# A change to a kernel

A Trainium2 kernel in raw Bass. Each change is traced through the code before it is run; then its result is given, and at the end why.

## The inputs

From the reference program:

~~~python
kernel_name = 'mk_flamingo_gated_d2_seqx_r4_6d6212'
~~~

The reference program's inputs, by name, type and shape:

~~~text
x: float32 [32, 100, 256]
ctx_1024: float32 [32, 361, 256]
g_xattn: float32 [2]
g_ffn: float32 [2]
L0_xattn_Wq: float32 [256, 256]
L0_xattn_bq: float32 [256]
L0_xattn_Wk: float32 [256, 256]
L0_xattn_bk: float32 [256]
L0_xattn_Wv: float32 [256, 256]
L0_xattn_bv: float32 [256]
L0_xattn_Wo: float32 [256, 256]
L0_xattn_bo: float32 [256]
L0_ffn_gru_w_ih: float32 [3072, 256]
L0_ffn_gru_w_hh: float32 [3072, 1024]
L0_ffn_expr_w: float32 [1024, 256]
L0_ffn_ctx_w: float32 [1024, 256]
L0_ffn_ctx_b: float32 [1024]
L0_ffn_gate_w: float32 [8, 512, 256]
L0_ffn_up_w: float32 [8, 512, 256]
L0_ffn_down_w: float32 [8, 256, 512]
L0_ffn_shared_gate_w: float32 [512, 256]
L0_ffn_shared_up_w: float32 [512, 256]
L0_ffn_shared_down_w: float32 [256, 512]
L1_ffn_router_w: float32 [256, 8]
L1_ffn_w1: float32 [8, 256, 1024]
L1_ffn_b1: float32 [8, 1024]
L1_ffn_w2: float32 [8, 1024, 256]
L1_ffn_b2: float32 [8, 256]
~~~

## The kernel

This version passes the check below. Parts that the changes do not touch are left out, as marked.

~~~python
from contextlib import ExitStack
from dataclasses import dataclass
import concourse.bass as bass
from concourse import mybir
F32 = mybir.dt.float32
F16 = mybir.dt.float16
I32 = mybir.dt.int32
U32 = mybir.dt.uint32
ALU = mybir.AluOpType
ACT = mybir.ActivationFunctionType
AX = mybir.AxisListType
P = 128
B, S, DIM = 32, 100, 256
KV, KC = 361, 121
KVP = 3 * KC
KLAST = KV - 2 * KC
KT = DIM // P
HEADS, HD = 16, 16
HG = HEADS // 4
LN_EPS = 1e-5
class Chain:
    def __init__(self, engine, semaphore, start=0):
        self.engine, self.semaphore, self.value = engine, semaphore, start
    def step(self, instruction):
        self.value = self.value + 1
        instruction.then_inc(self.semaphore, 1)
        self.engine.wait_ge(self.semaphore, self.value)
    def together(self, *instructions):
        for instruction in instructions:
            instruction.then_inc(self.semaphore, 1)
        self.value = self.value + len(instructions)
        self.engine.wait_ge(self.semaphore, self.value)
def repeat(engine, count, turn_of):
    turn_of(0)
    with engine.Fori(1, count) as i:
        turn_of(i)
# ... lines 37 to 43 stand in the diff
        stats = ctx.enter_context(nc.sbuf_tensor(f"stats_{stage}", [S, GROUP, 6], F32))
        mean_var = ctx.enter_context(nc.sbuf_tensor(f"mean_var_{stage}", [S, GROUP, 2], F32))
        stats_done = ctx.enter_context(nc.semaphore(f"stats_done_{stage}"))
# ... lines 47 to 52 stand in the diff
            def _(sp):
                for g in range(B // GROUP):
                    some = slice(g * GROUP, (g + 1) * GROUP)
# ... lines 56 to 61 stand in the diff
                on_gpsimd(pool)
        @block.vector
        def _(dve):
            for g in range(B // GROUP):
                if source is not None:
                    dve.wait_ge(rows_in[g], 16)
                for u in range(GROUP):
                    nc.vector.bn_stats(stats[:, u, :], rows[:, GROUP * g + u, :]).then_inc(stats_done, 1)
                dve.wait_ge(taken, 2 * g)
                for u in range(GROUP):
                    dve.wait_ge(stats_done, GROUP * g + u + 1)
                    nc.vector.bn_aggr(mean_var[:, u, :], stats[:, u, :]).then_inc(aggregated, 1)
                dve.wait_ge(aggregated, GROUP * g + GROUP)
                group = slice(GROUP * g, GROUP * g + GROUP)
                nc.vector.tensor_copy(mean[:, group], mean_var[:, :, 0]).then_inc(taken, 1)
                nc.vector.tensor_scalar(rstd[:, group], mean_var[:, :, 1], LN_EPS, None, ALU.add).then_inc(taken, 1)
            dve.wait_ge(taken, 2 * (B // GROUP) - 1)
            dve.wait_ge(root_ready, 1)
            nc.vector.reciprocal(rstd, rstd).then_inc(aggregated, 1)
            dve.wait_ge(aggregated, B + 1)
        @block.scalar
        def _(act):
            act.wait_ge(taken, 2 * (B // GROUP))
            nc.scalar.activation(rstd, rstd, ACT.Sqrt).then_inc(root_ready, 1)
def normalize(nc, out, rows, mean, rstd, b):
    return nc.vector.tensor_scalar(out, rows, mean[:, bass.ds(b, 1)], rstd[:, bass.ds(b, 1)], ALU.subtract, ALU.mult)
def normalized_rows_out(nc, rows, mean, rstd, h_rows, hT, ident):
    AT_ONCE = 4
    with ExitStack() as ctx:
        h = [ctx.enter_context(nc.sbuf_tensor(f"h{u}", [S, DIM], F32)) for u in range(AT_ONCE)]
        turned = [ctx.enter_context(nc.psum_tensor(f"turned{u}", [P, 512], F32)) for u in range(AT_ONCE)]
# ... lines 93 to 96 left out
        block = ctx.enter_context(nc.Block())
        @block.vector
        def _(dve):
            def turn_of(i):
                for u in range(AT_ONCE):
                    b = AT_ONCE * i + u
                    dve.wait_ge(h_stored[u], 16 * i)
                    reused(dve, h_turned, i, u, AT_ONCE)
                    normalize(nc, h[u][:], rows[:, bass.ds(b, 1), :].rearrange("p a n -> p (a n)"), mean, rstd, b).then_inc(h_ready, 1)
            repeat(dve, B // AT_ONCE, turn_of)
        @block.tensor
        def _(pe):
            def turn_of(i):
                for u in range(AT_ONCE):
                    b = AT_ONCE * i + u
                    pe.wait_ge(h_ready, b + 1)
                    reused(pe, hT_ready, i, u, AT_ONCE)
                    for k in range(KT):
                        last = nc.tensor.transpose(turned[u][:, k * S:(k + 1) * S], h[u][:, k * P:(k + 1) * P], ident[0:S, 0:S])
                    last.then_inc(h_turned, 1)
            repeat(pe, B // AT_ONCE, turn_of)
        @block.scalar
        def _(act):
            def turn_of(i):
                for u in range(AT_ONCE):
                    b = AT_ONCE * i + u
                    act.wait_ge(h_turned, b + 1)
                    nc.scalar.copy(hT[:, :, :, bass.ds(b, 1)].rearrange("p k s a -> p k (s a)"),
                                   turned[u][:, 0:KT * S].rearrange("p (k s) -> p k s", k=KT)).then_inc(hT_ready, 1)
            repeat(act, B // AT_ONCE, turn_of)
            act.wait_ge(hT_ready, B)
        @block.sync
        def _(sp):
            def turn_of(i):
                for u in range(AT_ONCE):
                    b = AT_ONCE * i + u
                    sp.wait_ge(h_ready, b + 1)
                    sp.dma_start(h_rows[bass.ds(b, 1)].rearrange("a s d -> (a s) d"), h[u][:]).then_inc(h_stored[u], 16)
            repeat(sp, B // AT_ONCE, turn_of)
            for u in range(AT_ONCE):
                sp.wait_ge(h_stored[u], 16 * (B // AT_ONCE))
def constants(nc, pool, filled, ident, one_row):
    nc.gpsimd.memset(ident[:, :], 0.0).then_inc(filled, 1)
    nc.gpsimd.memset(one_row[:, :], 1.0).then_inc(filled, 1)
    pool.wait_ge(filled, 2)
# ... lines 142 to 147 stand in the diff
        turn_of(2 * i - 1, 1, False, False)
        turn_of(2 * i, 0, False, False)
    turn_of(count - 1, (count - 1) % 2, False, True)
def at_least(engine, semaphore, value):
    if not isinstance(value, int) or value > 0:
        engine.wait_ge(semaphore, value)
def attention_weights(nc, ctx, wqT, wkT, bqk, wvT, bv, woT, bo, head_mask, g_xattn):
    def sb(name, shape):
        return ctx.enter_context(nc.sbuf_tensor("att_" + name, shape, F32))
    tiles = [sb(name, [P, KT, DIM]) for name in ("wq", "wk", "wv", "wo")]
    tiles += [sb("bq_bk", [P, 2, KT]), sb("head_mask", [P, 2]), sb("bv_all", [P, DIM]), sb("bo_gated", [P, DIM]),
              sb("gate", [P, 2])]
    sources = [wqT, wkT, wvT, woT, bqk, head_mask] + [row.partition_broadcast(P) for row in (bv, bo, g_xattn)]
    return tiles, sources
def attention(nc, rows, mean, rstd, ctxT, weights, weights_in, x1, ident,
              whh, whhT, whh_in, to_clear, cleared_rows):
    with ExitStack() as ctx:
        def sb(name, shape, dt=F32):
            return ctx.enter_context(nc.sbuf_tensor("att_" + name, shape, dt))
        def ps(name):
            return ctx.enter_context(nc.psum_tensor("att_" + name, [P, 512], F32))
        def sem(name):
            return ctx.enter_context(nc.semaphore("att_" + name))
# ... lines 171 to 211 left out
        block = ctx.enter_context(nc.Block())
# ... lines 213 to 219 left out
        def _(sp):
            def turn_of(i):
                for u in range(2):
                    b = 2 * i + u
                    if not isinstance(i, int):
                        sp.wait_ge(v_ready, 3 * (b - 1))
                    sp.dma_start(c_in[u][:], ctxT[bass.ds(b, 1)].rearrange("a p k n -> (a p) k n")).then_inc(ctx_arrived[u], 16)
            repeat(sp, B // 2, turn_of)
# ... lines 228 to 312 left out
        def _(dve):
            def normalized(b):
                at_least(dve, xnT_psum, b)
                normalize(nc, xn[:], rows_of(b), mean, rstd, b).then_inc(xn_ready, 1)
# ... lines 317 to 376 left out
        def _(pe):
            def turn_x(b):
                pe.wait_ge(xn_ready, b + 1)
                for k in range(KT):
                    done = nc.tensor.transpose(misc[:, k * S:(k + 1) * S], xn[:, k * P:(k + 1) * P], ident[0:S, 0:S])
# ... lines 382 to 408 left out
            def turn_probs(b, h):
                pe.wait_ge(p_ready, HEADS * b + h + 1)
                at_least(pe, odd_ready if h % 2 else even_ready, HEADS // 2 * b + h // 2)
                for m in range(3):
                    done = nc.tensor.transpose(turned[h % 2][0:KC, m * S:(m + 1) * S], probs[h % KEPT][:, m * KC:(m + 1) * KC], ident[0:S, 0:S])
# ... lines 414 to 426 left out
            def turn_back(b):
                pe.wait_ge(att_ready, b + 1)
                for c in range(HG):
                    done = nc.tensor.transpose(misc[0:S, c * P:(c + 1) * P], att[:, c, :], ident[:, :])
                done.then_inc(back_psum, 1)
            def turn_attn(b):
                pe.wait_ge(attn_ready, b + 1)
                for k in range(KT):
                    done = nc.tensor.transpose(misc[:, 256 + k * S:256 + (k + 1) * S],
                                               attn[:].rearrange("p h d -> p (h d)")[:, k * P:(k + 1) * P], ident[0:S, 0:S])
# ... lines 437 to 542 left out
        rows = a.shape[1]
# ... lines 544 to 549 left out
    at, rows = place_of(n)
# ... lines 551 to 553 left out
def gru(nc, whh, whh_in, wihT, hT, wcT, ctx_b, weT, states, stat, ident, last, room, shared_w, shared_sources):
    with ExitStack() as ctx:
        def sb(name, shape, dt=F32):
            return ctx.enter_context(nc.sbuf_tensor("gru_" + name, shape, dt))
        def ps(name):
            return ctx.enter_context(nc.psum_tensor("gru_" + name, [P, 512], F32))
        def sem(name):
            return ctx.enter_context(nc.semaphore("gru_" + name))
# ... lines 562 to 575 left out
        ps_e = [ps("ps_e0"), ps("ps_e1")]
# ... lines 577 to 585 left out
        with ExitStack() as first:
# ... lines 587 to 590 left out
            def _(sp):
                sp.dma_start(wc, wcT).then_inc(small_in, 16)
                for q in range(4):
                    sp.dma_start(cb[32 * q:32 * q + 32, :], ctx_b[q * GQ:(q + 1) * GQ].partition_broadcast(32)).then_inc(small_in, 16)
                sp.dma_start(wih[:], wihT).then_inc(inputs_in, 16)
                sp.dma_start(we[:], weT).then_inc(inputs_in, 16)
                sp.wait_ge(small_in, 5 * 16)
                sp.wait_ge(inputs_in, 2 * 16)
                for tile, source in shared_sources:
                    sp.dma_start(tile, source).then_inc(last.shared_in, 16)
            @block.vector
            def _(dve):
                nc.vector.tensor_reduce(x_mean[:], hT[:].rearrange("p k s b -> p k b s"), AX.X, ALU.add).then_inc(dve_own, 1)
                dve.wait_ge(dve_own, 1)
                nc.vector.tensor_scalar(x_mean[:], x_mean[:], 1.0 / S, None, ALU.mult).then_inc(mean_ready, 1)
                dve.wait_ge(small_in, 5 * 16)
                dve.wait_ge(h0_psum, 1)
                nc.vector.tensor_tensor(h[0][:], ps_n[:, 0:GQ], cb, ALU.add).then_inc(h_ready, 1)
                dve.wait_ge(h_ready, 1)
            @block.tensor
            def _(pe):
                pe.wait_ge(small_in, 5 * 16)
                pe.wait_ge(mean_ready, 1)
                for q in range(4):
                    for k in range(KT):
                        last = nc.tensor.matmul(ps_n[32 * q:32 * q + 32, 0:GQ], x_mean[:, k, :], wc[:, k, q * GQ:(q + 1) * GQ],
                                                start=(k == 0), stop=(k == KT - 1))
                last.then_inc(h0_psum, 1)
        block = ctx.enter_context(nc.Block())
# ... lines 620 to 626 left out
        def _(sp):
            def turn_of(it):
                for j in range(STEPS):
                    u = (j + 1) % 2
                    sp.wait_ge(h_ready, STEPS * it + j + 2)
                    sp.dma_start(states[bass.ds(it, 1), j].rearrange("a b (q n) -> (a q) b n", q=4), h[u][:]).then_inc(stored[u], 16)
                for u in range(2):
                    sp.wait_ge(stored[u], 16 * 2 * it + 32)
                sp.wait_ge(prod_ready, 4 * it)
                sp.dma_start(routed.rearrange("p e d -> p (e d)"),
                             states[bass.ds(it, 1)].rearrange("a j b n -> (a j b) n")).then_inc(routed_in, 16)
            repeat(sp, TILES, turn_of)
        @block.gpsimd
        def _(pool):
            def take_inputs(it, u):
                nc.gpsimd.tensor_copy(xt[u], hT[:, :, bass.ds(STEPS * it, STEPS), :]).then_inc(xt_ready, 1)
            def steps(it, u):
                for j in range(STEPS):
                    pool.wait_ge(stateT_ready[0], STEPS * it + j + 1)
                    if j == 0 and u is not None:
# ... lines 647 to 686 left out
        def _(act):
            def turn_of(it):
                for j in range(STEPS):
# ... lines 690 to 692 left out
                    if j >= 2:
                        act.wait_ge(e_done, STEPS * it + 2 * (j - 1))
                        at_least(act, prod_ready, 4 * (it - 1) + 1)
                        nc.scalar.copy(expr.rearrange("p e d -> p (e d)")[:, (j - 2) * 512:(j - 1) * 512], ps_e[j - 2][:, :]).then_inc(e_copied, 1)
# ... lines 697 to 703 left out
        def _(pe):
            pe.wait_ge(whh_in, 16 * GC)
            def steps(it, u):
                pe.wait_ge(xt_ready, it + 1)
                for j in range(STEPS):
# ... lines 709 to 720 left out
                    for half in range(2):
                        nc.tensor.transpose(ps_t[half][:, 0:P], h[j % 2][:, half * P:(half + 1) * P], ident[:, :]).then_inc(turned, 1)
                    if j % 2 == 0:
                        pe.wait_ge(e_copied, 2 * it)
                    for k in range(KT):
                        last = nc.tensor.matmul(ps_e[j // 2][:, (j % 2) * GQ:(j % 2 + 1) * GQ], xt[u][:, k, :, :].rearrange("p j b -> p (j b)"),
# ... lines 727 to 753 left out
def mixture_stage(nc, last, stat, weight, slot, tile_expert, iota_e, below, ones, ident, g_ffn, gate, hT, shared_w, experts_w,
            guT, dnT, h_rows, h_all, spare, moe_in, moe_out):
    with ExitStack() as ctx:
        def sb(name, shape, dt=F32):
            return ctx.enter_context(nc.sbuf_tensor("mix_" + name, shape, dt))
        def ps(name):
            return ctx.enter_context(nc.psum_tensor("mix_" + name, [P, 512], F32))
        def sem(name):
            return ctx.enter_context(nc.semaphore("mix_" + name))
# ... lines 763 to 806 left out
        ps_r, ps_x, ps_m, ps_y = ps("ps_r"), ps("ps_x"), ps("ps_m"), ps("ps_y")
# ... lines 808 to 810 left out
        ps_t = [ps_y, ps_m]
# ... lines 812 to 814 left out
        own, filled = sem("own"), sem("filled")
# ... lines 816 to 827 left out
        block = ctx.enter_context(nc.Block())
# ... lines 829 to 891 left out
        def _(act):
# ... lines 893 to 935 left out
            def take_y(n, u, first):
# ... lines 937 to 939 left out
                nc.scalar.copy(y[u], ps_y[:, 0:DIM]).then_inc(y_ready, 1)
# ... lines 941 to 967 left out
        def routing_steps(dve):
            v = nc.vector
            chain = Chain(dve, own)
# ... lines 971 to 1162 left out
        def _(pe):
# ... lines 1164 to 1200 left out
            def turn_x(n, u, count):
                pe.wait_ge(xs_in[u], count)
                if not isinstance(n, int) or n > 0:
                    pe.wait_ge(xT_ready, n)
                for k in range(KT):
                    done = nc.tensor.transpose(ps_x[:, k * P:(k + 1) * P], xs[u][:, k * P:(k + 1) * P], ident[:, :])
                done.then_inc(x_turned, 1)
            def up(psum, half, e, u):
                for k in range(KT):
                    done = nc.tensor.matmul(psum[:, :], xT[u][:, k, :],
# ... lines 1211 to 1213 left out
            def turn_mid(n, u):
                pe.wait_ge(mid_ready, n + 1)
                for c in range(FC):
                    done = nc.tensor.transpose(ps_m[:, c * P:(c + 1) * P], mid[u][:, c * P:(c + 1) * P], ident[:, :])
                done.then_inc(m_turned, 1)
            def down(n, e):
                pe.wait_ge(midT_ready, n + 1)
                for c in range(FC):
                    done = nc.tensor.matmul(ps_y[:, 0:DIM], midT[:, c, :],
# ... lines 1223 to 1257 left out
def combine(nc, moe_out, x1, weight, slot, gate, x2):
    with ExitStack() as ctx:
        def sb(name, shape, dt=F32):
            return ctx.enter_context(nc.sbuf_tensor("mix_" + name, shape, dt))
        def sem(name):
            return ctx.enter_context(nc.semaphore("mix_" + name))
# ... lines 1264 to 1270 left out
        own, x2_ready = sem("combine_own"), sem("x2_ready")
        x2_stored = [sem(f"x2_stored{u}") for u in range(2)]
        block = ctx.enter_context(nc.Block())
# ... lines 1274 to 1277 left out
        def _(sp):
            for g in range(GROUPS):
                u = g % 2
                if g >= 2:
                    sp.wait_ge(x2_stored[u], 16 * STEPS * (g // 2))
                sp.dma_start(shared[u][:], shared_rows[g]).then_inc(rows_in[u], 16)
                for j in range(STEPS):
                    sp.dma_start(x[u][32 * j:32 * j + 32], group_of(x1, g, j)).then_inc(rows_in[u], 16)
        @block.gpsimd
        def _(pool):
            for it in range(TILES):
                g, t = divmod(it, N)
                if g >= 2:
                    pool.wait_ge(x2_ready, it - 2 * N + 1)
                for k in range(2):
                    nc.gpsimd.indirect_dma_start(pair[g % 2][k][:, t, :], None, moe_out,
                                                 bass.IndirectOffsetOnAxis(ap=slot[:, it, k:k + 1], axis=0)).then_inc(pair_in[it % (2 * N)], 16)
        @block.vector
        def _(dve):
            chain = Chain(dve, own)
            for it in range(TILES):
                g, t = divmod(it, N)
                u = g % 2
                if t == 0:
                    dve.wait_ge(rows_in[u], 16 * (STEPS + 1) * (g // 2 + 1))
                dve.wait_ge(pair_in[it % (2 * N)], 32 * (it // (2 * N) + 1))
                for k in range(2):
                    chain.step(nc.vector.scalar_tensor_tensor(shared[u][:, t, :], pair[u][k][:, t, :], weight[:, it, k:k + 1],
                                                              shared[u][:, t, :], ALU.mult, ALU.add))
                nc.vector.scalar_tensor_tensor(x[u][:, t, :], shared[u][:, t, :], gate[:, 0:1], x[u][:, t, :],
                                               ALU.mult, ALU.add).then_inc(x2_ready, 1)
        @block.scalar
        def _(act):
            for g in range(GROUPS):
                u = g % 2
                act.wait_ge(x2_ready, N * g + N)
                for j in range(STEPS):
                    act.dma_start(group_of(x2, g, j), x[u][32 * j:32 * j + 32]).then_inc(x2_stored[u], 16)
            for u in range(2):
                act.wait_ge(x2_stored[u], 16 * STEPS * len(range(u, GROUPS, 2)))
BANDS = 4
BAND = -(-KV // BANDS)
LAST_BAND = KV - (BANDS - 1) * BAND
SKEW = 2
DSTEPS = S + SKEW * (BANDS - 1)
# ... lines 1323 to 1325 left out
def distances(nc, rows, mean, rstd, ctxT, table, ones, ident):
    AT_ONCE = 4
    with ExitStack() as ctx:
        def sb(name, shape, dt=F32):
            return ctx.enter_context(nc.sbuf_tensor("dist_" + name, shape, dt))
        def sem(name):
            return ctx.enter_context(nc.semaphore("dist_" + name))
# ... lines 1333 to 1339 left out
        ps_x = [ctx.enter_context(nc.psum_tensor(f"d_ps_x{u}", [P, 512], F32)) for u in range(AT_ONCE)]
        ps_d = [ctx.enter_context(nc.psum_tensor(f"d_ps_d{u}", [P, 512], F32)) for u in range(AT_ONCE)]
# ... lines 1342 to 1346 left out
        block = ctx.enter_context(nc.Block())
# ... lines 1348 to 1368 left out
        def _(pool):
            def turn_of(i):
                for u in range(AT_ONCE):
                    pool.wait_ge(ctx_in[u], 16 * i + 16)
                    reused(pool, summed, i, u, AT_ONCE)
                    nc.gpsimd.tensor_tensor(square[u][:], c_in[u][:, :, 0:KV], c_in[u][:, :, 0:KV], ALU.mult).then_inc(squared, 1)
            turn_of(0)
            nc.gpsimd.memset(table[:, 0:SKEW * (BANDS - 1), :], FAR).then_inc(cleared, 1)
            nc.gpsimd.memset(table[:, S:DSTEPS, :], FAR).then_inc(cleared, 1)
            nc.gpsimd.memset(table[:, SKEW * (BANDS - 1):S, LAST_BAND:BAND], FAR).then_inc(cleared, 1)
            with pool.Fori(1, B // AT_ONCE) as i:
                turn_of(i)
        @block.vector
        def _(dve):
            def turn_of(i):
                for u in range(AT_ONCE):
# ... lines 1385 to 1387 left out
                    normalize(nc, xn[u][:], rows[:, bass.ds(b, 1), :].rearrange("p a n -> p (a n)"), mean, rstd, b).then_inc(xn_ready, 1)
# ... lines 1389 to 1400 left out
        def _(act):
            def turn_of(i):
                for u in range(AT_ONCE):
                    b = AT_ONCE * i + u
                    act.wait_ge(xn_ready, b + 1)
                    reused(act, square_ready, i, u, AT_ONCE)
                    nc.scalar.activation(xx[u][:], xn[u][:], ACT.Square, accum_out=norm[u][:, 0:1]).then_inc(norm_ready, 1)
                for u in range(AT_ONCE):
                    b = AT_ONCE * i + u
                    act.wait_ge(square_ready, b + 1)
                    nc.scalar.activation(dist[u][:], dist[u][:], ACT.Sqrt).then_inc(dist_ready, 1)
            repeat(act, B // AT_ONCE, turn_of)
        @block.tensor
        def _(pe):
            def turn_of(i):
                for u in range(AT_ONCE):
# ... lines 1417 to 1419 left out
                    for k in range(KT):
                        last = nc.tensor.transpose(ps_x[u][:, k * S:(k + 1) * S], xn[u][:, k * P:(k + 1) * P], ident[0:S, 0:S])
# ... lines 1422 to 1434 left out
def align(nc, rows, table, ctx_rows, ident, g_xattn, gate):
# ... lines 1436 to 1439 left out
    with ExitStack() as ctx:
        def sb(name, shape, dt=F32):
            return ctx.enter_context(nc.sbuf_tensor("align_" + name, shape, dt))
        def sem(name):
            return ctx.enter_context(nc.semaphore("align_" + name))
        cost = sb("cost", [P, DSTEPS + 2, BAND + 1])
        least = sb("least", [P, BAND])
        diagonal_first = sb("diagonal_first", [P, DSTEPS, BAND], F16)
        leaves = sb("leaves", [P, DSTEPS, BAND], F16)
        words = DSTEPS * BAND
# ... lines 1450 to 1455 left out
        reach = sb("reach", [P, DSTEPS + 1])
# ... lines 1457 to 1462 left out
        ps_g = [ctx.enter_context(nc.psum_tensor(f"e_ps_g{u}", [P, 512], F32)) for u in range(2)]
        ps_e = [ctx.enter_context(nc.psum_tensor(f"e_ps{u}", [P, 512], F32)) for u in range(4)]
        set_up, own, edge, back_edge = sem("set_up"), sem("own"), sem("edge"), sem("back_edge")
# ... lines 1466 to 1469 left out
        block = ctx.enter_context(nc.Block())
        FORWARD = 2 * DSTEPS
        POINTERS = FORWARD + 6
# ... lines 1473 to 1489 left out
        def _(sp):
            sp.dma_start(gate[:, :], g_xattn.partition_broadcast(P)).then_inc(gate_in, 16)
            for b in range(B):
                if b >= AHEAD:
                    sp.wait_ge(summed, b - AHEAD + 1)
                sp.dma_start(c_rows[b % AHEAD][:], ctx_rows[b]).then_inc(ctx_in[b % AHEAD], 16)
        @block.vector
        def _(dve):
            v = nc.vector
            dve.wait_ge(set_up, COST_SET)
            def least_of(s):
                here = cost[:, s, :]
                v.tensor_tensor(least[:], here[:, 0:BAND], here[:, 1:BAND + 1], ALU.min).then_inc(own, 1)
            least_of(0)
            for s in range(DSTEPS):
                after = cost[:, s + 1, :]
                dve.wait_ge(own, 2 * s + 1)
                if s >= SKEW:
                    dve.wait_ge(edge, (BANDS - 1) * (s - SKEW + 1))
                v.tensor_tensor_scan(after[:, 1:BAND + 1], least[:], table[:, s, :], after[:, 0:1], ALU.min, ALU.add).then_inc(own, 1)
                dve.wait_ge(own, 2 * s + 2)
                if s + 1 < DSTEPS:
                    least_of(s + 1)
            dve.wait_ge(set_up, ALL_SET)
            chain = Chain(dve, own, FORWARD)
            before, at = cost[:, 0:DSTEPS, :], cost[:, 1:DSTEPS + 1, :]
# ... lines 1516 to 1519 left out
            chain.together(v.tensor_tensor(leaves[:], leaves[:], leaf, ALU.max),
                           v.tensor_tensor(diagonal_first[:], place[:].unsqueeze(1).to_broadcast([P, DSTEPS, BAND]), diagonal_first[:], ALU.subtract))
            chain.step(v.tensor_tensor(leaf, diagonal_first[:], leaves[:], ALU.mult))
            for n in range(DSTEPS):
                turn = masked[:, n % TURNS, :]
                v.scalar_tensor_tensor(turn[:, 0:BAND], place[:], reach[:, n:n + 1], leaf[:, DSTEPS - 1 - n, :],
                                       ALU.is_le, ALU.mult).then_inc(own, 1)
                dve.wait_ge(own, POINTERS + 2 * n + 1)
                if n >= SKEW:
                    dve.wait_ge(back_edge, (BANDS - 1) * (n - SKEW + 1))
                v.tensor_reduce(reach[:, n + 1:n + 2], turn, AX.X, ALU.max).then_inc(own, 1)
                dve.wait_ge(own, POINTERS + 2 * n + 2)
# ... lines 1532 to 1543 left out
            def add(b):
                dve.wait_ge(summed, b + 1)
                v.scalar_tensor_tensor(rows[:, b, :], ps_e[b % 4][0:S, 0:DIM], gate[0:S, 1:2], rows[:, b, :], ALU.mult, ALU.add).then_inc(added, 1)
# ... lines 1547 to 1551 left out
                for b in range(GROUP * g, GROUP * g + GROUP):
                    add(b)
            dve.wait_ge(added, B)
        @block.scalar
        def _(act):
            act.wait_ge(gate_in, 16)
            nc.scalar.activation(gate[:, :], gate[:, :], ACT.Tanh).then_inc(gate_ready, 1)
            act.wait_ge(set_up, ALL_SET)
            for s in range(DSTEPS - SKEW):
                act.wait_ge(own, 2 * s + 2)
                for r in range(1, BANDS):
                    nc.scalar.copy(cost[band(r), s + SKEW + 1, 0:1], cost[band(r - 1), s + 1, BAND:BAND + 1]).then_inc(edge, 1)
            for n in range(DSTEPS - SKEW):
                act.wait_ge(own, POINTERS + 2 * n + 2)
                for r in range(BANDS - 1):
                    nc.scalar.copy(masked[band(r), (n + SKEW) % TURNS, BAND:BAND + 1], reach[band(r + 1), n + 1:n + 2]).then_inc(back_edge, 1)
            for g in range(GROUPS):
                act.wait_ge(spread, g + 1)
                if g >= 2:
                    act.wait_ge(pick_ready, 3 * (g - 1))
                nc.scalar.copy(ends[g % 2][:, :, ::-1], ps_g[g % 2][0:KC, 0:GROUP * (S + 1)].rearrange("p (g s) -> p g s", g=GROUP)).then_inc(ends_ready, 1)
# ... lines 1573 to 1578 stand in the diff
                if g >= 2:
                    pe.wait_ge(ends_ready, g - 1)
                for k in range(GROUP):
                    b = GROUP * g + k
                    done = nc.tensor.matmul(ps_g[g % 2][0:KC, k * (S + 1):(k + 1) * (S + 1)], ident[0:B, b:b + 1].to_broadcast([B, KC]),
                                            reach[0:B, first:first + S + 1], start=True, stop=True)
                done.then_inc(spread, 1)
            spread_ends(0)
            spread_ends(1)
            for g in range(GROUPS):
                pe.wait_ge(pick_ready, 3 * g + 3)
                if g + 2 < GROUPS:
                    spread_ends(g + 2)
                for k in range(GROUP):
                    b = GROUP * g + k
                    pe.wait_ge(ctx_in[b % AHEAD], 16 * (b // AHEAD) + 16)
                    if b >= 4:
                        pe.wait_ge(added, b - 3)
                    for m in range(3):
                        done = nc.tensor.matmul(ps_e[b % 4][0:S, 0:DIM], pick[g % 2][:, m, k, :], c_rows[b % AHEAD][:, m, :],
# ... lines 1599 to 1604 left out
def route_once(nc, rows, mean, rstd, router, below, ones, ident, iota_s, xn_all, slot_put, slot_get, keep_gate, gate):
    AT_ONCE = 4
    with ExitStack() as ctx:
        def sb(name, shape, dt=F32):
            return ctx.enter_context(nc.sbuf_tensor("once_" + name, shape, dt))
        def sem(name):
            return ctx.enter_context(nc.semaphore("once_" + name))
# ... lines 1612 to 1628 left out
        ps_x = [ctx.enter_context(nc.psum_tensor(f"r_ps_x{u}", [P, 512], F32)) for u in range(AT_ONCE)]
        ps_l = ctx.enter_context(nc.psum_tensor("r_ps_l", [P, 512], F32))
        ps_rank = ctx.enter_context(nc.psum_tensor("r_ps_rank", [P, 512], F32))
        ps_total = ctx.enter_context(nc.psum_tensor("r_ps_total", [P, 512], F32))
        router_in, filled = sem("router_in"), sem("r_filled")
        xn_ready, turned, xT_ready, scored = sem("r_xn_ready"), sem("r_turned"), sem("r_xT_ready"), sem("scored")
        exp_in, exp_out, hot_ready, ranked, own = sem("r_exp_in"), sem("r_exp_out"), sem("r_hot_ready"), sem("r_ranked"), sem("r_own")
        block = ctx.enter_context(nc.Block())
        @block.sync
        def _(sp):
            sp.dma_start(wr[:], router).then_inc(router_in, 16)
            sp.wait_ge(router_in, 16)
        @block.gpsimd
        def _(pool):
            nc.gpsimd.iota(token_i[:], pattern=[[S, B]], base=TOKENS, channel_multiplier=1).then_inc(filled, 1)
            nc.gpsimd.memset(zeros[:], 0.0).then_inc(filled, 1)
            pool.wait_ge(filled, 2)
            nc.gpsimd.tensor_copy(token[:], token_i[:]).then_inc(filled, 1)
        @block.tensor
        def _(pe):
            pe.wait_ge(router_in, 16)
            def turn_of(i):
                for u in range(AT_ONCE):
# ... lines 1652 to 1654 left out
                    for k in range(KT):
                        last = nc.tensor.transpose(ps_x[u][:, k * S:(k + 1) * S], x_now[u][:, k * P:(k + 1) * P], ident[0:S, 0:S])
# ... lines 1657 to 1669 left out
        def _(act):
            def turn_of(i):
                for u in range(AT_ONCE):
                    b = AT_ONCE * i + u
                    act.wait_ge(turned, b + 1)
                    reused(act, scored, i, u, AT_ONCE)
                    nc.scalar.copy(xT[u][:].rearrange("p k s -> p (k s)"), ps_x[u][:, 0:KT * S]).then_inc(xT_ready, 1)
                    nc.scalar.copy(xn_all[:, bass.ds(b, 1), :].rearrange("p a n -> p (a n)"), x_now[u][:]).then_inc(kept, 1)
            repeat(act, B // AT_ONCE, turn_of)
            act.wait_ge(exp_in, 1)
            nc.scalar.activation(logit[:], logit[:], ACT.Exp).then_inc(exp_out, 1)
            act.wait_ge(kept, B)
        @block.vector
        def _(dve):
            v = nc.vector
            chain = Chain(dve, own)
            def turn_of(i):
                for u in range(AT_ONCE):
# ... lines 1688 to 1690 left out
                    normalize(nc, x_now[u][:], rows[:, bass.ds(b, 1), :].rearrange("p a n -> p (a n)"), mean, rstd, b).then_inc(xn_ready, 1)
# ... lines 1692 to 1724 left out
            chain.step(v.tensor_tensor(beyond[:], beyond[:], token[:], ALU.mult))
            chain.step(v.tensor_tensor(place[:], place[:], beyond[:], ALU.add))
            chain.step(v.tensor_copy(slot_put[:], place[:]))
def capacity_experts(nc, xn_all, slot_put, buffer, result, w1, b1, w2, b2, ident):
    with ExitStack() as ctx:
        def sb(name, shape, dt=F32):
            return ctx.enter_context(nc.sbuf_tensor("cap_" + name, shape, dt))
        def ps(name):
            return ctx.enter_context(nc.psum_tensor("cap_" + name, [P, 512], F32))
        def sem(name):
            return ctx.enter_context(nc.semaphore("cap_" + name))
        w1_sb = [sb(f"w1_{u}", [P, KT, F2]) for u in range(2)]
        w2_sb = [sb(f"w2_{u}", [P, F2C, DIM]) for u in range(2)]
        b2_sb = [sb(f"b2_{u}", [S, DIM]) for u in range(2)]
        b1_sb = sb("b1_sb", [P, EXPERTS, F2C])
        x = [sb(f"f_x{u}", [S, CT, DIM]) for u in range(2)]
        xT = sb("f_xT", [P, KT, CAPACITY])
        mid = sb("f_mid", [P, F2C, CAPACITY])
        y = [sb(f"f_y{u}", [S, CT, DIM]) for u in range(2)]
        ps_x = [ps(f"f_ps_x{u}") for u in range(KT)]
# ... lines 1745 to 1751 stand in the diff
        block = ctx.enter_context(nc.Block())
        def one(dram, e):
            return dram[bass.ds(e, 1)]
        @block.sync
        def _(sp):
            sp.dma_start(b1_sb[:], b1).then_inc(bias_in, 16)
            def load_x(e, u):
                sp.dma_start(x[u][:], buffer[bass.ds(e * CAPACITY, CAPACITY), :].rearrange("(c s) d -> s c d", s=S)).then_inc(x_in[u], 16)
            def load_weights(e, u):
                sp.dma_start(w1_sb[u][:], one(w1, e).rearrange("a p k n -> (a p) k n")).then_inc(loaded[u], 16)
                sp.dma_start(w2_sb[u][:], one(w2, e).rearrange("a p k n -> (a p) k n")).then_inc(loaded[u], 16)
                sp.dma_start(b2_sb[u][:], one(b2, e).rearrange("a n -> (a n)").partition_broadcast(S)).then_inc(loaded[u], 16)
            for u in range(2):
                load_weights(u, u)
            sp.wait_ge(dispatched, 16 * B)
            for u in range(2):
                load_x(u, u)
            with sp.Fori(1, EXPERTS // 2) as i:
                for u in range(2):
                    sp.wait_ge(y_ready, CT * (2 * i + u - 1))
                    load_x(2 * i + u, u)
                    load_weights(2 * i + u, u)
            sp.wait_ge(bias_in, 16)
        @block.gpsimd
        def _(pool):
# ... lines 1777 to 1782 stand in the diff
                    e = 2 * i + u
                    pool.wait_ge(y_ready, CT * e + CT)
                    pool.dma_start(result[bass.ds(e * CAPACITY, CAPACITY), :].rearrange("(c s) d -> s c d", s=S), y[u][:]).then_inc(stored[u], 16)
            repeat(pool, EXPERTS // 2, turn_of)
            for u in range(2):
                pool.wait_ge(stored[u], 16 * (EXPERTS // 2))
        @block.tensor
        def _(pe):
            def turn_x(e, u):
                pe.wait_ge(x_in[u], 8 * (e - u) + 16)
                for k in range(KT):
# ... lines 1794 to 1799 stand in the diff
                    e = 2 * i + u
                    pe.wait_ge(loaded[u], 48 * i + 48)
                    pe.wait_ge(xT_ready, KT * e + KT)
                    for f in range(F2C):
                        n = F2C * e + f
                        if f >= 2:
                            pe.wait_ge(mid_ready, n - 1)
                        else:
                            pe.wait_ge(mid_ready, F2C * e)
                        for k in range(KT):
                            last = nc.tensor.matmul(ps_m[f % 2][:, 0:CAPACITY], w1_sb[u][:, k, f * P:(f + 1) * P], xT[:, k, :],
                                                    start=(k == 0), stop=(k == KT - 1))
                        last.then_inc(m_done, 1)
                    if u == 0 or more:
                        turn_x(e + 1, 1 - u)
                    pe.wait_ge(mid_ready, F2C * e + F2C)
                    for c in range(CT):
                        if c >= 2:
                            pe.wait_ge(y_ready, CT * e + c - 1)
                        else:
                            pe.wait_ge(y_ready, CT * e)
                        for f in range(F2C):
                            last = nc.tensor.matmul(ps_y[c % 2][0:S, 0:DIM], mid[:, f, c * S:(c + 1) * S], w2_sb[u][:, f, :],
# ... lines 1823 to 1827 left out
        def _(act):
            act.wait_ge(bias_in, 16)
            def turn_of(i):
                for u in range(2):
                    e = 2 * i + u
                    act.wait_ge(y_done, CT * e)
                    for f in range(F2C):
                        act.wait_ge(m_done, F2C * e + f + 1)
                        nc.scalar.activation(mid[:, f, :], ps_m[f % 2][:, 0:CAPACITY], ACT.Relu,
                                             bias=b1_sb[:, bass.ds(e, 1), f:f + 1].rearrange("p a n -> p (a n)")).then_inc(mid_ready, 1)
            repeat(act, EXPERTS // 2, turn_of)
        @block.vector
        def _(dve):
# ... lines 1841 to 1845 left out
            def turns_of(i, more=True):
                for u in range(2):
# ... lines 1848 to 1853 left out
                    for c in range(CT):
                        dve.wait_ge(y_done, CT * e + c + 1)
                        nc.vector.tensor_tensor(y[u][:, c, :], ps_y[c % 2][0:S, 0:DIM], b2_sb[u][:], ALU.add).then_inc(y_ready, 1)
# ... lines 1857 to 1865 left out
        block = ctx.enter_context(nc.Block())
        @block.gpsimd
        def _(pool):
            for b in range(B):
                if b >= N:
                    pool.wait_ge(out_ready, b - N + 1)
                nc.gpsimd.indirect_dma_start(got[b % N][:], None, result,
                                             bass.IndirectOffsetOnAxis(ap=slot_get[:, b:b + 1], axis=0)).then_inc(got_in[b % N], 16)
        @block.vector
        def _(dve):
            for b in range(B):
                dve.wait_ge(got_in[b % N], 16 * (b // N + 1))
                nc.vector.scalar_tensor_tensor(rows[:, b, :], got[b % N][:], keep_gate[:, b:b + 1], rows[:, b, :],
                                               ALU.mult, ALU.add).then_inc(out_ready, 1)
        @block.sync
        def _(sp):
            def turn_of(b):
                sp.wait_ge(out_ready, b + 1)
                sp.dma_start(out[bass.ds(b, 1)].rearrange("a s d -> (a s) d"),
                             rows[:, bass.ds(b, 1), :].rearrange("p a n -> p (a n)")).then_inc(out_stored, 16)
            repeat(sp, B, turn_of)
            sp.wait_ge(out_stored, 16 * B)
# ... lines 1888 to 1902 left out
        def _(pool):
            for first in starts:
                stop = first
                while stop in numbers:
                    stop += 1
                pool.dma_reset(range(first, stop))
                pool.sem_clear(range(first, stop))
def build(nc, x, ctx_rows, ctxT, wqT, wkT, bqk, wvT, bv, woT, bo, head_mask, g_xattn, g_ffn, whhT, wihT, wcT, ctx_b, weT, guT, dnT,
# ... lines 1911 to 1924 left out
    with ExitStack() as ctx:
        def sb(stack, name, shape, dt=F32, **more):
            return stack.enter_context(nc.sbuf_tensor(name, shape, dt, **more))
        ident = sb(ctx, "ident", [P, P])
# ... lines 1929 to 1937 left out
        filled = ctx.enter_context(nc.semaphore("const_filled"))
        counted = ctx.enter_context(nc.semaphore("counted"))
        with ExitStack() as mixture:
# ... lines 1941 to 1945 left out
            with ExitStack() as recurrent:
                whh = sb(recurrent, "whh", [P, GC, 3 * GD])
                with ExitStack() as first:
                    rows = sb(first, "rows_x", [S, B, DIM], side="right")
                    mean = sb(first, "mean_x", [S, B], side="right")
                    rstd = sb(first, "rstd_x", [S, B], side="right")
                    with ExitStack() as attending:
                        weights, sources = attention_weights(nc, attending, wqT, wkT, bqk, wvT, bv, woT, bo, head_mask, g_xattn)
                        def load_weights(sp):
                            for tile, source in zip(weights, sources):
                                sp.dma_start(tile[:], source).then_inc(weights_in, 16)
                        with ExitStack() as counting:
                            counted_e = sb(counting, "counted_e", [P, TILES, EXPERTS], I32)
                            counted_s = sb(counting, "counted_s", [S, B, EXPERTS], I32)
                            def make_constants(pool):
                                constants(nc, pool, filled, ident, ones)
                                constants_for_routing(nc, pool, counted, below, iota_e, iota_s, counted_e, counted_s)
                            row_statistics(nc, "x", rows, mean[:], rstd[:], source=x, on_sync=load_weights, on_gpsimd=make_constants)
                        attention(nc, rows, mean, rstd, ctxT, weights, weights_in, x1, ident,
                                  whh, whhT, whh_in, to_clear, cleared_rows)
                    row_statistics(nc, "x1", rows, mean[:], rstd[:])
                    hT = sb(recurrent, "hT", [P, KT, S, B])
                    normalized_rows_out(nc, rows, mean, rstd, h_rows, hT, ident)
                h_all = sb(recurrent, "h_all", [P, TILES, DIM])
                shared_w = sb(recurrent, "shared_w", [P, 3 * GD])
                room = h_all[:].rearrange("p t d -> p (t d)")
                last = Products(room[:, 0:GD].rearrange("p (e d) -> p e d", e=EXPERTS), room[:, GD:2 * GD].rearrange("p (e d) -> p e d", e=EXPERTS),
                                room[:, 2 * GD:4 * GD].rearrange("p (r d) -> p r d", d=RD), *last_sems)
                shared_sources = [(shared_w[:, 0:KT * 2 * FF], guT[:, EXPERTS].rearrange("p k n -> p (k n)")),
                                  (shared_w[:, KT * 2 * FF:], dnT[:, EXPERTS].rearrange("p k n -> p (k n)"))]
                gru(nc, whh, whh_in, wihT, hT, wcT, ctx_b, weT, states, stat, ident, last, room[:, 4 * GD:], shared_w, shared_sources)
                mixture_stage(nc, last, stat, weight, slot, tile_expert, iota_e, below, ones, ident, g_ffn, gate, hT, shared_w, whh,
                              guT, dnT, h_rows, h_all, room[:, 4 * GD:], moe_in, moe_out)
            combine(nc, moe_out, x1, weight, slot, gate, x2)
        clear_semaphores(nc)
        rows = sb(ctx, "rows", [S, B, DIM])
        mean = sb(ctx, "mean", [S, B])
        rstd = sb(ctx, "rstd", [S, B])
        row_statistics(nc, "x2", rows, mean[:], rstd[:], source=x2)
        with ExitStack() as alignment:
# ... lines 1986 to 1992 stand in the diff
            slot_get = sb(last, "slot_get", [S, B], U32)
            keep_gate = sb(last, "keep_gate", [S, B])
            route_once(nc, rows, mean, rstd, router, below, ones, ident, iota_s, xn_all, slot_put, slot_get, keep_gate, gate)
            capacity_experts(nc, xn_all, slot_put, buffer, result, w1, b1, w2, b2, ident)
            finish(nc, rows, result, slot_get, keep_gate, out)
def layouts(i):
    import numpy as np
    def tiles(w):
        return w.T.reshape(-1, P, w.shape[0]).transpose(1, 0, 2)
    att, ffn, moe = "L0_xattn_", "L0_ffn_", "L1_ffn_"
    ctxT = np.zeros((B, P, KT, KVP), i["ctx_1024"].dtype)
    ctxT[..., 0:KV] = i["ctx_1024"].reshape(B, KV, KT, P).transpose(0, 3, 2, 1)
    ctx_rows = np.zeros((B, KVP, DIM), i["ctx_1024"].dtype)
    ctx_rows[:, 0:KV] = i["ctx_1024"]
    ctx_rows = ctx_rows.reshape(B, 3, KC, DIM).transpose(0, 2, 1, 3)
    head_mask = np.tile(np.repeat(np.eye(2, dtype=np.float32) * -HD ** -0.5, HD, axis=0), (P // (2 * HD), 1))
    def by_strip(w):
        return w.reshape((KT, 2, 4, HD) + w.shape[1:]).swapaxes(1, 2).reshape(w.shape)
    def with_shared(name):
        return np.concatenate([i[ffn + name], i[ffn + "shared_" + name][None]])
# ... lines 2013 to 2044 left out
~~~

## The check

Each version is built for the chip and then run in the instruction-level simulator with its race detector on. The run must end, and the outputs must be finite and agree with the reference within bounds. A version can fail by a data race, a semaphore race, a deadlock, NaN or inf, wrong values, a read of memory that it has not written, or a refusal by the build. The simulator fills memory that was never written with NaN and refuses most reads of bytes that still belong to an earlier tile.

## Change 1, to the kernel above

~~~diff
--- before.py
+++ after.py
@@ -37,7 +37,7 @@
 def reused(engine, semaphore, i, u, of, per=1):
     if not isinstance(i, int):
         engine.wait_ge(semaphore, per * (of * (i - 1) + u + 1))
-def row_statistics(nc, stage, rows, mean, rstd, source=None, on_sync=None, on_gpsimd=None):
+def row_statistics(nc, stage, rows, mean, rstd, source=None, on_sync=None, on_gpsimd=None, busy_ident=None):
     with ExitStack() as ctx:
         GROUP = 8
         rows_in = [ctx.enter_context(nc.semaphore(f"rows_in_{stage}_{g}")) for g in range(B // GROUP)]
@@ -47,6 +47,7 @@
         aggregated = ctx.enter_context(nc.semaphore(f"aggregated_{stage}"))
         taken = ctx.enter_context(nc.semaphore(f"taken_{stage}"))
         root_ready = ctx.enter_context(nc.semaphore(f"root_ready_{stage}"))
+        ps_idle = ctx.enter_context(nc.psum_tensor(f"ps_idle_{stage}", [P, 512], F32))
         block = ctx.enter_context(nc.Block())
         if source is not None:
             @block.sync
@@ -56,6 +57,12 @@
                     sp.dma_start(rows[:, some, :], source[some].rearrange("b s d -> s b d")).then_inc(rows_in[g], 16)
                 if on_sync:
                     on_sync(sp)
+        if busy_ident is not None:
+            @block.tensor
+            def _(pe):
+                for b in range(0, B, 2):
+                    pe.wait_ge(stats_done, b + 1)
+                    idle_products(nc, ps_idle, busy_ident, 4)
         if on_gpsimd:
             @block.gpsimd
             def _(pool):
@@ -142,6 +149,9 @@
     nc.gpsimd.affine_select(out=ident[:, :], in_=ident[:, :], compare_op=ALU.not_equal, fill=1.0,
                             base=0, pattern=[[-1, P]], channel_multiplier=1).then_inc(filled, 1)
     pool.wait_ge(filled, 3)
+def idle_products(nc, psum, ident, count):
+    for _ in range(count):
+        nc.tensor.matmul(psum[:, 0:P], ident[:, :], ident[:, :], start=True, stop=True)
 def pipelined(engine, count, turn_of):
     turn_of(0, 0, True, False)
     with engine.Fori(1, count // 2) as i:
@@ -1573,6 +1583,9 @@
         @block.tensor
         def _(pe):
             first = SKEW * (BANDS - 1)
+            for n in range(DSTEPS - 50, DSTEPS - 4, 2):
+                pe.wait_ge(own, POINTERS + 2 * n)
+                idle_products(nc, ps_e[3], ident, 3)
             def spread_ends(g):
                 if g == 0:
                     pe.wait_ge(own, POINTERS + 2 * DSTEPS)
@@ -1745,7 +1758,8 @@
         ps_m = [ps(f"f_ps_m{u}") for u in range(2)]
         ps_y = [ps(f"f_ps_y{u}") for u in range(2)]
         bias_in = sem("f_bias_in")
-        dispatched = sem("f_dispatched")
+        dispatched, issued = sem("f_dispatched"), sem("f_issued")
+        mark = sb("f_mark", [1, B // 4])
         x_in, loaded, stored = ([sem(f"f_{what}{u}") for u in range(2)] for what in ("x_in", "loaded", "stored"))
         turned, xT_ready, m_done, mid_ready, y_done, y_ready = (sem("f_turned"), sem("f_xT_ready"), sem("f_m_done"),
                                                                sem("f_mid_ready"), sem("f_y_done"), sem("f_y_ready"))
@@ -1777,6 +1791,8 @@
             for b in range(B):
                 nc.gpsimd.indirect_dma_start(buffer, bass.IndirectOffsetOnAxis(ap=slot_put[:, b:b + 1], axis=0),
                                              xn_all[:, b, :], None).then_inc(dispatched, 16)
+                if b % 4 == 3:
+                    nc.gpsimd.memset(mark[:, b // 4:b // 4 + 1], 0.0).then_inc(issued, 1)
             pool.wait_ge(dispatched, 16 * B)
             def turn_of(i):
                 for u in range(2):
@@ -1794,6 +1810,9 @@
                     for c in range(CT):
                         last = nc.tensor.transpose(ps_x[k][:, c * S:(c + 1) * S], x[u][:, c, k * P:(k + 1) * P], ident[0:S, 0:S])
                     last.then_inc(turned, 1)
+            for n in range(B // 4 - 1):
+                pe.wait_ge(issued, n + 1)
+                idle_products(nc, ps_y[0], ident, 12)
             turn_x(0, 0)
             def turns_of(i, more=True):
                 for u in range(2):
@@ -1986,7 +2005,7 @@
             table = sb(alignment, "table", [P, DSTEPS, BAND])
             distances(nc, rows, mean, rstd, ctxT, table, ones, ident)
             align(nc, rows, table, ctx_rows, ident, g_xattn, gate_x)
-        row_statistics(nc, "x3", rows, mean[:], rstd[:])
+        row_statistics(nc, "x3", rows, mean[:], rstd[:], busy_ident=ident)
         with ExitStack() as last:
             xn_all = sb(last, "xn_all", [S, B, DIM])
             slot_put = sb(last, "slot_put", [S, B], U32)
~~~

### Trace

1. The hunks, in order.
 - `row_statistics` gains `busy_ident` and a PSUM tensor `ps_idle_{stage}` ([P, 512] F32, one bank), allocated at all four calls (x, x1, x2, x3).
 - A PE body runs only when `busy_ident` is given. It waits on `stats_done` and writes `ps_idle`.
 - `idle_products` is new: `count` matmuls of `ident` by `ident` into `psum[:, 0:P]`.
 - `align`: PE waits on `own` and writes `ps_e[3]` before the spread of ends.
 - `capacity_experts`: new semaphore `issued`, new SBUF tensor `mark` ([1, 8] F32), a Pool memset after every fourth scatter, and PE waits on `issued` followed by products into `ps_y[0]`.
 - `build`: the x3 call passes `busy_ident=ident`.

2. Legality of `idle_products`. Both operands are `ident[:, :]`, [128, 128] F32 in SBUF; the output is 128 partitions by 128 fp32 columns, 512 bytes of a 2 KiB bank. K = M = N = 128 is within limits. `ident` is filled during stage x by `constants`, which ends in `pool.wait_ge(filled, 3)`, and earlier stages already use it for transposes. Each product has `start=True`, so it overwrites. Nothing reads the result, and ident times ident is finite. The operands are sound.

3. PSUM room for `ps_idle`. `distances` allocates 4 `ps_x` and 4 `ps_d` banks, which fills all 8, so nothing in `build` that is still live at that point holds a bank. `row_statistics` opens its own `ExitStack` and frees the bank on return. Stages x and x1 precede `gru` and follow or precede scoped users: x runs before `attention` opens its stack, x1 after it closes. One bank therefore fits at every call. In x, x1 and x2 the bank is neither written nor read.

4. x3, the PE loop: `for b in range(0, B, 2): pe.wait_ge(stats_done, b + 1)`. The waits are 1, 3, ..., 31. DVE runs 32 `bn_stats`, each incrementing by 1, so 31 is reached. Can DVE stall? It waits on `taken`, `stats_done`, `aggregated` and `root_ready`, none of which PE raises, and `source` is None so `rows_in` is not awaited. ACT waits for `taken` at 8 as before. The only incrementer of `stats_done` is the VectorE queue, which the Trainium skill's PSUM page describes as strict FIFO, so threshold 1 or 17 is met by one definite increment. No hang and no ambiguous wait.

5. x3, the last products. They carry no increment. Who touches that bank next? `route_once` allocates `ps_x[0..3]` and then three more banks. With banks handed out from the start, the bank becomes `r_ps_x0`, whose first access is a PE transpose; ACT reads it only after `act.wait_ge(turned, b + 1)`. The Trainium skill's TensorE page states that MATMULs start and complete in program order, so the increment behind those transposes covers the idle products. If another placement made it `ps_l`, `ps_rank` or `ps_total`, PE would still be first, since those are matmul results. `ident` has no later writer. This closes on PE order.

6. `align`: thresholds. DSTEPS = 100 + 2*3 = 106, FORWARD = 212, POINTERS = 218. The loop takes n = 56, 58, ..., 100, so the waits are 330, 334, ..., 418. On DVE, step n raises `own` to POINTERS + 2n + 1 and then POINTERS + 2n + 2. Threshold POINTERS + 2*56 = 330 is met by the reduce of step 55: 218 + 110 + 2 = 330. The next increment follows `dve.wait_ge(own, POINTERS + 2 * n + 2)`, so no second increment is in flight. The last value, 418, is met by step 99; DVE ends at 430, the value `spread_ends(0)` awaits. Do DVE or ACT need PE during the backward pass? DVE waits on `back_edge` from ACT, and ACT waits on `own`. Neither waits for PE, so no cycle appears.

7. `align`: bank `ps_e[3]`. Its first real use is b = 3: a matmul into `ps_e[3][0:S, 0:DIM]`, followed by the increment that `add` awaits as `summed`. The idle writes precede it on PE in program order; the real group's start flag lies in an omitted continuation, but the bank previously held no zero seed written within `align`, so the group had to start itself. Does the earlier write now race with `distances`? Its `ps_d` reads feed `table`, which DVE consumed in full in the forward pass, before `own` reached 330. The readers are therefore finished. `ps_g` sits in other banks, so ACT's reads of `ps_g` do not collide.

8. `capacity_experts`: Pool side. For b = 3, 7, ..., 31 a memset writes `mark[:, 0:1]` up to `mark[:, 7:8]`, within 8 columns. It is a one-partition SBUF write, legal on Pool. The columns are disjoint and nothing reads them. The increments total 8. PE waits 1 to 7 (`range(B // 4 - 1)`), all reachable. Does a memset depend on PE? Pool's loop has no wait before `dispatched`, and SP loads `x` after `dispatched` reaches 512. PE then enters `turn_x(0, 0)` as before. No cycle.

9. Is a partial `issued` value ambiguous? Pool alone raises it, in queue order, so n + 1 means the first n + 1 memsets. PE takes no data from them, and `dispatched` is untouched: it still receives 16 per scatter and is waited on only at the full 16*B.

10. The eighth memset: nobody waits for it. Could a later owner of those 4 bytes race? Within this block `mark` has its own bytes. Afterwards `finish` allocates `got` from the freed base, whereas `mark` lies behind both `w1`, both `w2`, `x`, `xT`, `mid` and `y`. Every `got` buffer is 1 KiB per partition; the number N is not printed. A Pool-issued gather into those bytes is the only plausible overlap. The suspicion is remote, though N being unseen leaves a residue.

11. Bank `ps_y[0]`: two `ps_x` and two `ps_m` come first, so it is the fifth bank, formerly `r_ps_l`. Its readers in `route_once` finished before `slot_put` was computed, and DVE's `chain.step` waits for that copy. The first real use is the c = 0 matmul group, on PE after the idle products, and DVE reads it only after `y_done`. Bank and order hold.

12. Space: `mark` adds 32 bytes per partition at most; one semaphore is added. `clear_semaphores` runs before x2, and its omitted lines decide how numbers are recycled; `issued` belongs to a stage entered after it. Growth is too small to matter on the printed lines.

13. Weighing. No certain fault appears. The riskiest new accesses are the x3 products left without an increment, closed by PE program order and `act.wait_ge(turned, b + 1)`, and the unobserved last memset, closed by its placement. The forecast is a pass, with a data race as the small remainder.

Verdict before the run: it passes the check (chance of passing: 88 in 100).

### Result

The version passed the check. It also gave the right result on a Trainium2 chip.

## Why change 1 passed

A near version failed with a semaphore race:

~~~text
SemaphoreRace: PE (I-11860) waits for semaphore $179 cap_f_dispatched >= 64, which can be met by Pool (I-11721) (incremented it to 16), Pool (I-11724) (incremented it to 32), Pool (I-11727) (incremented it to 48), Pool (I-11730) (incremented it to 64) and also by Pool (I-11796) (incremented it to 416), Pool (I-11799) (incremented it to 432), Pool (I-11802) (incremented it to 448), Pool (I-11805) (incremented it to 464): on hardware the wait may pass after either.
~~~

From that version to this one:

~~~diff
--- before.py
+++ after.py
@@ -1759,5 +1759,6 @@
         ps_y = [ps(f"f_ps_y{u}") for u in range(2)]
         bias_in = sem("f_bias_in")
-        dispatched = sem("f_dispatched")
+        dispatched, issued = sem("f_dispatched"), sem("f_issued")
+        mark = sb("f_mark", [1, B // 4])
         x_in, loaded, stored = ([sem(f"f_{what}{u}") for u in range(2)] for what in ("x_in", "loaded", "stored"))
         turned, xT_ready, m_done, mid_ready, y_done, y_ready = (sem("f_turned"), sem("f_xT_ready"), sem("f_m_done"),
@@ -1791,4 +1792,6 @@
                 nc.gpsimd.indirect_dma_start(buffer, bass.IndirectOffsetOnAxis(ap=slot_put[:, b:b + 1], axis=0),
                                              xn_all[:, b, :], None).then_inc(dispatched, 16)
+                if b % 4 == 3:
+                    nc.gpsimd.memset(mark[:, b // 4:b // 4 + 1], 0.0).then_inc(issued, 1)
             pool.wait_ge(dispatched, 16 * B)
             def turn_of(i):
@@ -1808,7 +1811,7 @@
                         last = nc.tensor.transpose(ps_x[k][:, c * S:(c + 1) * S], x[u][:, c, k * P:(k + 1) * P], ident[0:S, 0:S])
                     last.then_inc(turned, 1)
-            for b in range(4, B, 2):
-                pe.wait_ge(dispatched, 16 * b)
-                idle_products(nc, ps_y[0], ident, 6)
+            for n in range(B // 4 - 1):
+                pe.wait_ge(issued, n + 1)
+                idle_products(nc, ps_y[0], ident, 12)
             turn_x(0, 0)
             def turns_of(i, more=True):
~~~

The place most easily broken is PE's wait on progress inside Pool's scatter loop.

In the near version PE waited on `dispatched` at `16 * b`, while Pool issues all 32 scatters with no wait between them. The message shows the first such wait, >= 64, met by scatters 1 to 4 (16 to 64) or by scatters 26 to 29 (416 to 464). The Trainium skill's DMA page gives the rule: nothing orders DMAs across the engines, and DMAs in flight that share a semaphore can fill each other's count, so only the full count says which landed.

This version keeps `dispatched` for the full `16 * B` = 512, awaited by SP and Pool. PE waits on `issued`, raised only by `nc.gpsimd.memset(mark[:, b // 4:b // 4 + 1], 0.0).then_inc(issued, 1)`. Those are compute instructions on one queue, which the skill's PSUM page calls strict FIFO, so value n + 1 has one meaning. Eight increments exist; PE awaits 1 to 7.

`issued` does not say that any scatter landed. That suffices, since `idle_products` reads only `ident`, and `turn_x` still waits on `x_in`, loaded by SP after 512.

The trace in hindsight. The forecast was right. Step 9 decided it: `issued` is raised "in queue order" and `dispatched` is awaited "only at the full 16*B". Pool alone raised `dispatched` too, so the queue order of compute instructions carries that step, and step 13 ranked other accesses as riskier. Step 7 infers the real group's start flag from a left-out line. Step 10 takes the size of `got` from left-out lines and leaves N open, and step 12 leaves semaphore recycling open. The result settles the doubt over the unawaited eighth memset in the simulator, and the chip run gave the right result.

To carry over. When another engine paces itself on a run of DMAs, check that it does not wait for a partial count of a semaphore that several DMAs in flight share, unless each increment that the wait does not count is ordered after the wait or after the increments that it counts; a count raised by compute instructions of one queue whose engine has not waited for those DMAs shows only their issue progress, so check that the waiter needs no landed data.
